# A change to a kernel

A Trainium2 kernel in Tile for eight cores. Each change is traced through the code before it is run; then its result is given, and at the end why.

## The inputs

From the reference program:

~~~python
kernel_name = 'mk_seq_postln_d1_jaxref_r8_7f67aa'
~~~

The reference program's inputs, by name, type and shape, before any split over the cores:

~~~text
L0_attn_X: bfloat16 [1, 1024, 256]
L0_attn_W_in: bfloat16 [768, 256]
L0_attn_b_in: bfloat16 [768]
L0_attn_W_out: bfloat16 [256, 256]
L0_attn_b_out: bfloat16 [256]
L0_ffn_gate_w: bfloat16 [256, 8]
L0_ffn_fc1_w: bfloat16 [8, 256, 256]
L0_ffn_fc1_b: bfloat16 [8, 256]
L0_ffn_fc2_w: bfloat16 [8, 256, 256]
L0_ffn_fc2_b: bfloat16 [8, 256]
L0_ffn_alpha: bfloat16 [8]
~~~

## The kernel

This version passes the check below.

~~~python
import numpy as np
import ml_dtypes
import concourse.bass as bass
from concourse import mybir
BF = mybir.dt.bfloat16
F32 = mybir.dt.float32
U32 = mybir.dt.uint32
ALU = mybir.AluOpType
ACTF = mybir.ActivationFunctionType
AX = mybir.AxisListType
GROUPS = [list(range(8))]
T, D, E = 128, 256, 8
def input_shard_spec():
    return {"L0_attn_X": (None, ("core_a", "core_b", "hbm"), None)}
def _rope_tables():
    rot = 128
    inv = 1.0 / 10000.0 ** (np.arange(0, rot, 2, dtype=np.float64) / rot)
    ang = np.repeat(np.arange(1024, dtype=np.float64)[:, None] * inv[None, :], 2, axis=1)
    sign = np.where(np.arange(rot) % 2 == 0, -1.0, 1.0)
    cos, sin = np.cos(ang), np.sin(ang) * sign
    tab = np.zeros((8, 128, 4, 128))
    for r in range(8):
        rows = slice(r * 128, (r + 1) * 128)
        tab[r, :, 0], tab[r, :, 1] = sin[rows], cos[rows]
        tab[r, :, 2], tab[r, :, 3] = sin[rows].T, cos[rows].T
    return tab.astype(ml_dtypes.bfloat16)
def _selector():
    return np.repeat(np.eye(16), 128, axis=1).astype(ml_dtypes.bfloat16)
def kernel(tc, ins, outs):
    nc = tc.nc
    with tc.sbuf_pool(name="sb", bufs=1) as sb, tc.psum_pool(name="ps", bufs=1) as pp, tc.manual_schedule():
        _body(tc, nc, ins, outs[0], sb, pp)
def _body(tc, nc, ins, out, sb, pp):
    x = ins["L0_attn_X"]
    w_in, w_out = ins["L0_attn_W_in"], ins["L0_attn_W_out"]
    tab_d = nc.inline_tensor(_rope_tables(), name="rope_tab")
    sel_d = nc.inline_tensor(_selector(), name="sel_tab")
    mm = nc.tensor.matmul
    act = nc.scalar.activation
    ve, gp, sp, sc = nc.vector, nc.gpsimd, nc.sync, nc.scalar
    def st(shape, dt, name):
        return sb.tile(shape, dt, name=name)
    def bank(name):
        return pp.tile([128, 512], F32, name=name, tag="bank", bufs=7)
    xs = st([128, D], BF, "xs")
    wk = st([128, 2, 256], BF, "wk")
    wv = st([128, 2, 256], BF, "wv")
    wq = st([128, 2, 256], BF, "wq")
    wo = st([128, 2, 256], BF, "wo")
    tab = st([128, 4, 128], BF, "tab")
    brow = st([1, 3, 384], BF, "brow")
    bocol = st([128, 2], BF, "bocol")
    gw = st([128, 2, 8], BF, "gw")
    alp = st([128, 8], BF, "alp")
    b1 = st([16, 128], BF, "b1")
    b2 = st([8, 256], BF, "b2")
    sel = st([16, 2048], BF, "sel")
    w1 = [st([128, 2, 2, 256], BF, "w1_%d" % j) for j in range(4)]
    w2 = [st([128, 2, 2, 256], BF, "w2_%d" % j) for j in range(4)]
    both = st([128, 256], BF, "both")
    swp, idn = both[:, 0:128], both[:, 128:256]
    cen = st([128, 2, 256], BF, "cen")
    ones = st([1, 128], BF, "ones")
    eps = st([128, 1], F32, "eps")
    iota8 = st([128, 8], F32, "iota8")
    zero = st([128, 128], BF, "zero")
    dummy = st([128, 1], F32, "dummy")
    sc.dma_start(out=xs[:], in_=x[0])
    sp.dma_start(out=wk[:], in_=w_in[256:512].rearrange("(j p) d -> p j d", p=128))
    sc.dma_start(out=wv[:], in_=w_in[512:768].rearrange("(j p) d -> p j d", p=128))
    sp.dma_start(out=wq[:], in_=w_in[0:256].rearrange("(j p) d -> p j d", p=128))
    pid = sp.partition_id()
    sp.dma_start(out=tab[:], in_=tab_d[bass.ds(pid, 1)].rearrange("o p a f -> (o p) a f"))
    sp.dma_start(out=wo[:], in_=w_out[:, :].rearrange("(j p) d -> p j d", p=128))
    def load_w1(j):
        sp.dma_start(out=w1[j][:], in_=ins["L0_ffn_fc1_w"][2 * j:2 * j + 2].rearrange("e (k p) i -> p e k i", p=128))
    def load_w2(j):
        return sp.dma_start(out=w2[j][:], in_=ins["L0_ffn_fc2_w"][2 * j:2 * j + 2].rearrange("e (k p) i -> p e k i", p=128))
    load_w1(0)
    load_w1(1)
    sp.dma_start(out=b1[:], in_=ins["L0_ffn_fc1_b"].rearrange("e (h p) -> (e h) p", p=128))
    sp.dma_start(out=gw[:], in_=ins["L0_ffn_gate_w"].rearrange("(k p) e -> p k e", p=128))
    load_w1(2)
    load_w1(3)
    sp.dma_start(out=alp[:], in_=ins["L0_ffn_alpha"].rearrange("(o e) -> o e", o=1).broadcast_to([128, 8]))
    sp.dma_start(out=b2[:], in_=ins["L0_ffn_fc2_b"][:, :])
    ve.memset(zero[:], 0.0)
    ve.memset(eps[:], 1e-5)
    ve.memset(ones[:], 1.0)
    gp.dma_start(out=brow[:, :, 128:384], in_=ins["L0_attn_b_in"].rearrange("(o c e) -> o c e", o=1, c=3))
    gp.affine_select(out=idn, in_=zero[:], compare_op=ALU.not_equal, fill=1.0, base=0, pattern=[[-1, 128]], channel_multiplier=1)
    idn2 = idn.rearrange("p (i c) -> p i c", c=2)
    swp2 = swp.rearrange("p (i c) -> p i c", c=2)
    ve.tensor_copy(swp2[:, :, 0:1], idn2[:, :, 1:2])
    ve.tensor_copy(swp2[:, :, 1:2], idn2[:, :, 0:1])
    gp.memset(cen[:], -1.0 / 256)
    act(dummy[:], eps[:], ACTF.Sqrt)
    tot = pp.tile([128, 512], F32, name="tot", tag="tot", bufs=1)
    def warm(n, cols=128):
        for _ in range(n):
            mm(tot[:, 0:cols], zero[:], zero[:, 0:cols], start=True, stop=True)
    warm(16)
    xT = st([128, 2, 128], BF, "xT")
    p_xt = bank("p_xt")
    for k in range(2):
        mm(p_xt[:, k * 128:(k + 1) * 128], xs[:, k * 128:(k + 1) * 128], idn, start=True, stop=True)
    ve.tensor_copy(xT[:, 0, :], p_xt[:, 0:128])
    sc.copy(xT[:, 1, :], p_xt[:, 128:256])
    warm(4)
    kT = st([128, 2, 384], BF, "kT")
    vT = st([128, 2, 256], BF, "vT")
    p_k0 = bank("p_k0")
    for k in range(2):
        mm(p_k0[:, k * 256:(k + 1) * 256], wk[:, 0, k * 128:(k + 1) * 128], both[:], start=True, stop=True)
    p_k1 = bank("p_k1")
    for k in range(2):
        mm(p_k1[:, k * 128:(k + 1) * 128], wk[:, 1, k * 128:(k + 1) * 128], idn, start=True, stop=True)
    ve.tensor_copy(kT[:, 0, 0:256], p_k0[:, 0:256])
    sc.copy(kT[:, 1, 0:256], p_k0[:, 256:512])
    sc.copy(kT[:, :, 256:384], p_k1[:, 0:256].rearrange("p (k e) -> p k e", k=2))
    p_v = bank("p_v")
    for k in range(2):
        for j in range(2):
            mm(p_v[:, k * 256 + j * 128:k * 256 + (j + 1) * 128], wv[:, j, k * 128:(k + 1) * 128], idn, start=True, stop=True)
    ve.tensor_copy(vT[:, 0, :], p_v[:, 0:256])
    sc.copy(vT[:, 1, :], p_v[:, 256:512])
    for j in (1, 0):
        src = brow[:, j, 128:256].rearrange("o (i c) -> o i c", c=2)
        dst = brow[:, j, 0:128].rearrange("o (i c) -> o i c", c=2)
        gp.tensor_copy(dst[:, :, 0:1], src[:, :, 1:2])
        gp.tensor_copy(dst[:, :, 1:2], src[:, :, 0:1])
    gp.tensor_tensor(cen[:, 0, 0:128], cen[:, 0, 0:128], idn, op=ALU.add)
    gp.tensor_tensor(cen[:, 1, 128:256], cen[:, 1, 128:256], idn, op=ALU.add)
    gp.dma_start(out=bocol[:], in_=ins["L0_attn_b_out"].rearrange("(j p) -> p j", p=128))
    gp.dma_start(out=sel[:], in_=sel_d[:, :])
    for e in range(E):
        gp.memset(iota8[:, e:e + 1], float(e))
    pk = bank("pk")
    pv = bank("pv")
    mm(pk[:, 0:384], ones[:], brow[:, 1, :], start=True, stop=False)
    mm(pv[:, 0:256], ones[:], brow[:, 2, 128:384], start=True, stop=False)
    for k in range(2):
        mm(pk[:, 0:384], xT[:, k, :], kT[:, k, :], start=False, stop=(k == 1))
    for k in range(2):
        mm(pv[:, 0:256], xT[:, k, :], vT[:, k, :], start=False, stop=(k == 1))
    ksq = st([128, 256], F32, "ksq")
    n2 = st([128, 1], F32, "n2")
    nrm = st([128, 1], F32, "nrm")
    nrm2 = st([128, 1], F32, "nrm2")
    rnb = st([128, 1], BF, "rnb")
    vs = st([128, 128], BF, "vs")
    g = st([128, 2, 128], BF, "g")
    pr = st([128, 2, 128], BF, "pr")
    pr2 = st([128, 128], BF, "pr2")
    act(ksq[:], pk[:, 128:384], ACTF.Square, accum_out=n2[:])
    ve.tensor_tensor(g[:].rearrange("p a f -> p (a f)"), pk[:, 0:256], tab[:, 0:2, :].rearrange("p a f -> p (a f)"), op=ALU.mult)
    sc.copy(vs[:], pv[:, 128:256])
    act(nrm[:], n2[:], ACTF.Sqrt)
    ve.tensor_tensor(pr[:], g[:], pv[:, None, 0:128].to_broadcast([128, 2, 128]), op=ALU.mult)
    ve.tensor_scalar(nrm2[:], nrm[:], 1e-12, None, op0=ALU.max)
    ve.tensor_tensor(pr2[:], pk[:, 256:384], vs[:], op=ALU.mult)
    with nc.allow_low_precision(reason="matmul operand"):
        ve.reciprocal(rnb[:], nrm2[:])
    qT = st([128, 2, 384], BF, "qT")
    woT = st([128, 2, 256], BF, "woT")
    p_q0 = bank("p_q0")
    for k in range(2):
        mm(p_q0[:, k * 256:(k + 1) * 256], wq[:, 0, k * 128:(k + 1) * 128], both[:], start=True, stop=True)
    p_q1 = bank("p_q1")
    for k in range(2):
        mm(p_q1[:, k * 128:(k + 1) * 128], wq[:, 1, k * 128:(k + 1) * 128], idn, start=True, stop=True)
    p_wo = bank("p_wo")
    for k in range(2):
        for j in range(2):
            mm(p_wo[:, k * 256:(k + 1) * 256], wo[:, j, k * 128:(k + 1) * 128], cen[:, j, :], start=(j == 0), stop=(j == 1))
    pa = bank("pa")
    mm(pa[:, 0:1], pr[:, 0, :], rnb[:], start=True, stop=False)
    mm(pa[:, 0:1], pr[:, 1, :], rnb[:], start=False, stop=True)
    mm(pa[:, 1:2], pr2[:], rnb[:], start=True, stop=True)
    a_loc = st([128, 2], F32, "a_loc")
    a_all = st([128, 8, 2], F32, "a_all")
    a_sum = st([128, 2], F32, "a_sum")
    a_cp = ve.tensor_copy(a_loc[:], pa[:, 0:2])
    with tc.collective(replica_groups=GROUPS, shared_outs=[a_all[:]], sems=1) as cc:
        (recv,) = cc.sems
        n = cc.remote_dma_broadcast_einops(a_all[:], a_loc[:], remote_sem=recv, repeat="R p f -> S p R f")
        cc.wait_inc(recv, n, acquire=[a_all[:]])
    for j in range(4):
        d = load_w2(j)
        tc.add_manual_dep(d.ins, a_cp.ins.name, mybir.DependencyInfo(mybir.DependencyClass.Sync, mybir.DependencyReason.DATA), reason="keep the queues free for the exchange")
    sc.copy(qT[:, :, 0:256], p_q0[:].rearrange("p (k e) -> p k e", k=2))
    sc.copy(qT[:, :, 256:384], p_q1[:, 0:256].rearrange("p (k e) -> p k e", k=2))
    sc.copy(woT[:].rearrange("p k e -> p (k e)"), p_wo[:])
    pq = bank("pq")
    for c in range(3):
        o = pq[:, c * 128:(c + 1) * 128]
        mm(o, brow[:, 0, c * 128:(c + 1) * 128], ones[:], start=True, stop=False)
        for k in range(2):
            mm(o, qT[:, k, c * 128:(c + 1) * 128], xT[:, k, :], start=False, stop=(k == 1))
    qg = st([128, 2, 128], BF, "qg")
    qr = st([128, 2, 128], BF, "qr")
    yT = st([128, 2, 128], BF, "yT")
    ve.tensor_tensor(qg[:].rearrange("p a f -> p (a f)"), pq[:, 0:256], tab[:, 2:4, :].rearrange("p a f -> p (a f)"), op=ALU.mult)
    sc.copy(qr[:, 1, :], pq[:, 256:384])
    ve.tensor_tensor(qr[:, 0, :], qg[:, 0, :], qg[:, 1, :], op=ALU.add)
    xb = st([128, 2, 128], BF, "xb")
    for k in range(2):
        gp.tensor_copy(xb[:, k, :], bocol[:, k:k + 1].to_broadcast([128, 128]))
    pre = bank("pre")
    for k in range(2):
        mm(pre[:, 0:256], xT[:, k, :], cen[:, k, :], start=(k == 0), stop=False)
        mm(pre[:, 0:256], xT[:, k, :], cen[:, k, :], start=False, stop=False)
        mm(pre[:, 0:256], xb[:, k, :], cen[:, k, :], start=False, stop=False)
    hs = []
    for j in range(4):
        h = bank("h%d" % j)
        hs.append(h)
        mm(h[:], b1[:], sel[:, j * 512:(j + 1) * 512], start=True, stop=True)
    warm(6)
    ve.reduce_sum(a_sum[:], a_all[:].rearrange("p r f -> p f r"), axis=AX.X)
    for k in range(2):
        ve.tensor_scalar(yT[:, k, :], qr[:, k, :], a_sum[:, k:k + 1], None, op0=ALU.mult)
        mm(pre[:, 0:256], yT[:, k, :], woT[:, k, :], start=False, stop=(k == 1))
    warm(12)
    sq = st([128, 256], F32, "sq")
    ss = st([128, 1], F32, "ss")
    sd = st([128, 1], F32, "sd")
    rs = st([128, 1], F32, "rs")
    preb = st([128, 256], BF, "preb")
    dg = st([128, 128], BF, "dg")
    x1 = st([128, 256], F32, "x1")
    act(sq[:], pre[:, 0:256], ACTF.Square, accum_out=ss[:])
    ve.tensor_copy(preb[:], pre[:, 0:256])
    act(sd[:], ss[:], ACTF.Sqrt, scale=1.0 / 256, bias=eps[:])
    act(dummy[:], eps[:], ACTF.Gelu)
    ve.reciprocal(rs[:], sd[:])
    ve.tensor_scalar(dg[:], idn, rs[:], None, op0=ALU.mult)
    px = bank("px")
    for k in range(2):
        mm(px[:, k * 128:(k + 1) * 128], preb[:, k * 128:(k + 1) * 128], dg[:], start=True, stop=True)
    x1T = st([128, 2, 128], BF, "x1T")
    ve.tensor_copy(x1T[:, 0, :], px[:, 0:128])
    ve.tensor_copy(x1T[:, 1, :], px[:, 128:256])
    act(x1[:], pre[:, 0:256], ACTF.Copy, scale=rs[:])
    warm(4)
    pg = bank("pg")
    for k in range(2):
        mm(pg[:, 0:8], x1T[:, k, :], gw[:, k, :], start=(k == 0), stop=(k == 1))
    m8 = st([128, 8], F32, "m8")
    mi = st([128, 8], U32, "mi")
    nm = st([128, 1], F32, "nm")
    th = st([128, 8], F32, "th")
    k1 = st([128, 8], F32, "k1")
    k2 = st([128, 8], F32, "k2")
    ka = st([128, 8], F32, "ka")
    ah = st([128, 8], F32, "ah")
    cmb = st([128, 8], F32, "cmb")
    cmbb = st([128, 8], BF, "cmbb")
    cT = st([8, 128], BF, "cT")
    ve.max(m8[:], pg[:, 0:8])
    ve.tensor_scalar(ah[:], alp[:], 0.5, None, op0=ALU.mult)
    ve.tensor_scalar(nm[:], m8[:, 0:1], m8[:, 1:2], -0.5, op0=ALU.add, op1=ALU.mult)
    ve.max_index(mi[:], m8[:], pg[:, 0:8])
    act(th[:], pg[:, 0:8], ACTF.Tanh, bias=nm[:])
    ve.tensor_scalar(k1[:], iota8[:], mi[:, 0:1], None, op0=ALU.is_equal)
    ve.scalar_tensor_tensor(k2[:], iota8[:], mi[:, 1:2], k1[:], op0=ALU.is_equal, op1=ALU.add)
    ve.tensor_tensor(ka[:], k2[:], ah[:], op=ALU.mult)
    ve.scalar_tensor_tensor(cmb[:], th[:], 1.0, ka[:], op0=ALU.add, op1=ALU.mult)
    ve.tensor_copy(cmbb[:], cmb[:])
    hT = [st([128, 512], BF, "hT%d" % j) for j in range(4)]
    def fc1(j):
        for g_ in range(4):
            e2, half = g_ // 2, g_ % 2
            for k in range(2):
                mm(hs[j][:, g_ * 128:(g_ + 1) * 128], w1[j][:, e2, k, half * 128:(half + 1) * 128], x1T[:, k, :],
                   start=False, stop=True, skip_group_check=True)
        act(hT[j][:], hs[j][:], ACTF.Gelu)
    ys = {}
    def fc2(e):
        y = ys[e] = bank("y%d" % e)
        for half in range(2):
            o = (e % 2) * 256 + half * 128
            mm(y[:, 0:256], hT[e // 2][:, o:o + 128], w2[e // 2][:, e % 2, half, :], start=(half == 0), stop=(half == 1))
    acc = [st([128, 256], F32, "acc%d" % i) for i in range(2)]
    state = [x1, 0]
    def add_dve(e):
        o = acc[state[1] % 2]
        ve.scalar_tensor_tensor(o[:], ys[e][:, 0:256], cmb[:, e:e + 1], state[0][:], op0=ALU.mult, op1=ALU.add)
        state[0] = o
        state[1] += 1
    zs = {}
    def scale_act(e):
        zs[e] = st([128, 256], BF, "z%d" % e)
        act(zs[e][:], ys[e][:, 0:256], ACTF.Copy, scale=cmb[:, e:e + 1])
    def add_pe(e, stop):
        mm(tot[:, 0:256], idn, zs[e][:], start=False, stop=stop)
    fc1(0)
    fc1(1)
    fc1(2)
    fc2(0)
    fc1(3)
    pc = bank("pc")
    mm(pc[0:8, 0:128], cmbb[:], idn, start=True, stop=True)
    fc2(1)
    add_dve(0)
    add_dve(1)
    sc.copy(cT[:], pc[0:8, 0:128])
    fc2(2)
    mm(tot[:, 0:256], cT[:], b2[:], start=True, stop=False)
    fc2(3)
    add_dve(2)
    add_dve(3)
    fc2(4)
    fc2(5)
    scale_act(5)
    add_dve(4)
    fc2(6)
    scale_act(6)
    fc2(7)
    scale_act(7)
    act(dummy[:], eps[:], ACTF.Sqrt)
    add_pe(5, False)
    add_pe(6, False)
    add_pe(7, True)
    fin = st([128, 256], F32, "fin")
    ve.tensor_tensor(fin[:], tot[:, 0:256], state[0][:], op=ALU.add)
    bs = st([128, 6], F32, "bs")
    mv = st([128, 2], F32, "mv")
    sd2 = st([128, 1], F32, "sd2")
    rs2 = st([128, 1], F32, "rs2")
    yo = st([128, 256], BF, "yo")
    ya = st([128, 8, 256], BF, "ya")
    ve.bn_stats(bs[:], fin[:])
    ve.bn_aggr(mv[:], bs[:])
    act(sd2[:], mv[:, 1:2], ACTF.Sqrt, bias=eps[:])
    ve.reciprocal(rs2[:], sd2[:])
    ve.tensor_scalar(yo[:], fin[:], mv[:, 0:1], rs2[:], op0=ALU.subtract, op1=ALU.mult)
    with tc.collective(replica_groups=GROUPS, shared_outs=[ya[:]], sems=1) as cc:
        (recv,) = cc.sems
        n = cc.remote_dma_broadcast_einops(ya[:], yo[:], remote_sem=recv, repeat="R p f -> S p R f")
        cc.wait_inc(recv, n, acquire=[ya[:]])
    sp.dma_start(out=out[0].rearrange("(r p) f -> p r f", p=128), in_=ya[:])
~~~

## The check

Each version is built for the chip and then run in the instruction-level simulator with its race detector on. The run must end, and the outputs must be finite and agree with the reference within bounds. A version can fail by a data race, a semaphore race, a deadlock, NaN or inf, wrong values, a read of memory that it has not written, or a refusal by the build. The simulator fills memory that was never written with NaN and refuses most reads of bytes that still belong to an earlier tile. Tile gives a tile its slot at its first write; tiles of one tag take their slots in the order in which the code first writes them, while other ready work may be reordered; a deadlock over slots is found when the kernel is built. The race detector takes semaphore waits and drains, with what follows from them, as order. Queue order serves between TensorE's matmuls and transposes, except in the row-tile case below; on another engine it does not order a compute instruction's write after an earlier compute instruction's read, whatever the distance. It also counts as data races, when nothing orders them, two engines on one PSUM bank and 32-partition quadrant, reads included; two matmuls from different row tiles of one tiling mode into one bank and quadrant; and two Pool instructions in which different Q7 cores both read or both write the same 16 partitions, the cores being counted from each operand's start partition. A wait on an engine's compute instruction covers its earlier compute instructions. Most reads of SBUF or PSUM bytes last written under another tensor's name are refused, padding included.

## Change 1, to the kernel above

~~~diff
--- before.py
+++ after.py
@@ -2,6 +2,7 @@
 import ml_dtypes
 import concourse.bass as bass
 from concourse import mybir
+from concourse.replica_groups import PhysicalAddress, get_dma_mask_from_physical, logical_to_physical_core_id
 BF = mybir.dt.bfloat16
 F32 = mybir.dt.float32
 U32 = mybir.dt.uint32
@@ -40,15 +41,18 @@
     ve, gp, sp, sc = nc.vector, nc.gpsimd, nc.sync, nc.scalar
     def st(shape, dt, name):
         return sb.tile(shape, dt, name=name)
-    def bank(name):
-        return pp.tile([128, 512], F32, name=name, tag="bank", bufs=7)
+    def bank(i, name):
+        return pp.tile([128, 512], F32, name=name, tag="b%d" % i, bufs=1)
+    def pair(shape, name):
+        return [st(shape, BF, "%s%d" % (name, k)) for k in range(2)]
     xs = st([128, D], BF, "xs")
     wk = st([128, 2, 256], BF, "wk")
     wv = st([128, 2, 256], BF, "wv")
     wq = st([128, 2, 256], BF, "wq")
     wo = st([128, 2, 256], BF, "wo")
     tab = st([128, 4, 128], BF, "tab")
-    brow = st([1, 3, 384], BF, "brow")
+    brow = st([1, 3, 256], BF, "brow")
+    bqs = st([1, 128], BF, "bqs")
     bocol = st([128, 2], BF, "bocol")
     gw = st([128, 2, 8], BF, "gw")
     alp = st([128, 8], BF, "alp")
@@ -60,120 +64,104 @@
     both = st([128, 256], BF, "both")
     swp, idn = both[:, 0:128], both[:, 128:256]
     cen = st([128, 2, 256], BF, "cen")
+    cen2 = st([128, 2, 256], BF, "cen2")
     ones = st([1, 128], BF, "ones")
-    eps = st([128, 1], F32, "eps")
     iota8 = st([128, 8], F32, "iota8")
-    zero = st([128, 128], BF, "zero")
+    zero = st([128, 512], BF, "zero")
     dummy = st([128, 1], F32, "dummy")
+    ya = st([128, 8, 256], BF, "ya")
+    sp.dma_start(out=wk[:], in_=w_in[256:512].rearrange("(j p) d -> p j d", p=128))
     sc.dma_start(out=xs[:], in_=x[0])
-    sp.dma_start(out=wk[:], in_=w_in[256:512].rearrange("(j p) d -> p j d", p=128))
+    pid = sp.partition_id()
     sc.dma_start(out=wv[:], in_=w_in[512:768].rearrange("(j p) d -> p j d", p=128))
-    sp.dma_start(out=wq[:], in_=w_in[0:256].rearrange("(j p) d -> p j d", p=128))
-    pid = sp.partition_id()
     sp.dma_start(out=tab[:], in_=tab_d[bass.ds(pid, 1)].rearrange("o p a f -> (o p) a f"))
+    sc.dma_start(out=wq[:], in_=w_in[0:256].rearrange("(j p) d -> p j d", p=128))
     sp.dma_start(out=wo[:], in_=w_out[:, :].rearrange("(j p) d -> p j d", p=128))
     def load_w1(j):
         sp.dma_start(out=w1[j][:], in_=ins["L0_ffn_fc1_w"][2 * j:2 * j + 2].rearrange("e (k p) i -> p e k i", p=128))
     def load_w2(j):
         return sp.dma_start(out=w2[j][:], in_=ins["L0_ffn_fc2_w"][2 * j:2 * j + 2].rearrange("e (k p) i -> p e k i", p=128))
+    sp.dma_start(out=gw[:], in_=ins["L0_ffn_gate_w"].rearrange("(k p) e -> p k e", p=128))
     load_w1(0)
     load_w1(1)
     sp.dma_start(out=b1[:], in_=ins["L0_ffn_fc1_b"].rearrange("e (h p) -> (e h) p", p=128))
-    sp.dma_start(out=gw[:], in_=ins["L0_ffn_gate_w"].rearrange("(k p) e -> p k e", p=128))
     load_w1(2)
     load_w1(3)
     sp.dma_start(out=alp[:], in_=ins["L0_ffn_alpha"].rearrange("(o e) -> o e", o=1).broadcast_to([128, 8]))
     sp.dma_start(out=b2[:], in_=ins["L0_ffn_fc2_b"][:, :])
     ve.memset(zero[:], 0.0)
-    ve.memset(eps[:], 1e-5)
     ve.memset(ones[:], 1.0)
-    gp.dma_start(out=brow[:, :, 128:384], in_=ins["L0_attn_b_in"].rearrange("(o c e) -> o c e", o=1, c=3))
-    gp.affine_select(out=idn, in_=zero[:], compare_op=ALU.not_equal, fill=1.0, base=0, pattern=[[-1, 128]], channel_multiplier=1)
+    ve.memset(dummy[:], 0.0)
+    act(dummy[:], dummy[:], ACTF.Gelu)
+    gp.dma_start(out=brow[:], in_=ins["L0_attn_b_in"].rearrange("(o c e) -> o c e", o=1, c=3))
+    gp.affine_select(out=idn, in_=zero[:, 0:128], compare_op=ALU.not_equal, fill=1.0, base=0, pattern=[[-1, 128]], channel_multiplier=1)
     idn2 = idn.rearrange("p (i c) -> p i c", c=2)
     swp2 = swp.rearrange("p (i c) -> p i c", c=2)
     ve.tensor_copy(swp2[:, :, 0:1], idn2[:, :, 1:2])
     ve.tensor_copy(swp2[:, :, 1:2], idn2[:, :, 0:1])
     gp.memset(cen[:], -1.0 / 256)
-    act(dummy[:], eps[:], ACTF.Sqrt)
+    gp.tensor_tensor(cen[:, 0, 0:128], cen[:, 0, 0:128], idn, op=ALU.add)
+    gp.tensor_tensor(cen[:, 1, 128:256], cen[:, 1, 128:256], idn, op=ALU.add)
+    gp.dma_start(out=bocol[:], in_=ins["L0_attn_b_out"].rearrange("(j p) -> p j", p=128))
+    bq2 = brow[:, 0, 0:128].rearrange("o (i c) -> o i c", c=2)
+    bqs2 = bqs[:].rearrange("o (i c) -> o i c", c=2)
+    gp.tensor_copy(bqs2[:, :, 0:1], bq2[:, :, 1:2])
+    gp.tensor_copy(bqs2[:, :, 1:2], bq2[:, :, 0:1])
     tot = pp.tile([128, 512], F32, name="tot", tag="tot", bufs=1)
     def warm(n, cols=128):
         for _ in range(n):
-            mm(tot[:, 0:cols], zero[:], zero[:, 0:cols], start=True, stop=True)
-    warm(16)
-    xT = st([128, 2, 128], BF, "xT")
-    p_xt = bank("p_xt")
-    for k in range(2):
-        mm(p_xt[:, k * 128:(k + 1) * 128], xs[:, k * 128:(k + 1) * 128], idn, start=True, stop=True)
-    ve.tensor_copy(xT[:, 0, :], p_xt[:, 0:128])
-    sc.copy(xT[:, 1, :], p_xt[:, 128:256])
-    warm(4)
-    kT = st([128, 2, 384], BF, "kT")
-    vT = st([128, 2, 256], BF, "vT")
-    p_k0 = bank("p_k0")
-    for k in range(2):
-        mm(p_k0[:, k * 256:(k + 1) * 256], wk[:, 0, k * 128:(k + 1) * 128], both[:], start=True, stop=True)
-    p_k1 = bank("p_k1")
-    for k in range(2):
-        mm(p_k1[:, k * 128:(k + 1) * 128], wk[:, 1, k * 128:(k + 1) * 128], idn, start=True, stop=True)
-    ve.tensor_copy(kT[:, 0, 0:256], p_k0[:, 0:256])
-    sc.copy(kT[:, 1, 0:256], p_k0[:, 256:512])
-    sc.copy(kT[:, :, 256:384], p_k1[:, 0:256].rearrange("p (k e) -> p k e", k=2))
-    p_v = bank("p_v")
-    for k in range(2):
-        for j in range(2):
-            mm(p_v[:, k * 256 + j * 128:k * 256 + (j + 1) * 128], wv[:, j, k * 128:(k + 1) * 128], idn, start=True, stop=True)
-    ve.tensor_copy(vT[:, 0, :], p_v[:, 0:256])
-    sc.copy(vT[:, 1, :], p_v[:, 256:512])
-    for j in (1, 0):
-        src = brow[:, j, 128:256].rearrange("o (i c) -> o i c", c=2)
-        dst = brow[:, j, 0:128].rearrange("o (i c) -> o i c", c=2)
-        gp.tensor_copy(dst[:, :, 0:1], src[:, :, 1:2])
-        gp.tensor_copy(dst[:, :, 1:2], src[:, :, 0:1])
-    gp.tensor_tensor(cen[:, 0, 0:128], cen[:, 0, 0:128], idn, op=ALU.add)
-    gp.tensor_tensor(cen[:, 1, 128:256], cen[:, 1, 128:256], idn, op=ALU.add)
-    gp.dma_start(out=bocol[:], in_=ins["L0_attn_b_out"].rearrange("(j p) -> p j", p=128))
-    gp.dma_start(out=sel[:], in_=sel_d[:, :])
-    for e in range(E):
-        gp.memset(iota8[:, e:e + 1], float(e))
-    pk = bank("pk")
-    pv = bank("pv")
-    mm(pk[:, 0:384], ones[:], brow[:, 1, :], start=True, stop=False)
-    mm(pv[:, 0:256], ones[:], brow[:, 2, 128:384], start=True, stop=False)
-    for k in range(2):
-        mm(pk[:, 0:384], xT[:, k, :], kT[:, k, :], start=False, stop=(k == 1))
-    for k in range(2):
-        mm(pv[:, 0:256], xT[:, k, :], vT[:, k, :], start=False, stop=(k == 1))
+            mm(tot[:, 0:cols], zero[:, 0:128], zero[:, 0:cols], start=True, stop=True)
+    kT, xT, vT = pair([128, 256], "kT"), pair([128, 128], "xT"), pair([128, 256], "vT")
+    warm(18)
+    pkT = [bank(k, "pkT%d" % k) for k in range(2)]
+    for k in range(2):
+        for j in range(2):
+            mm(pkT[k][:, j * 128:(j + 1) * 128], wk[:, j, k * 128:(k + 1) * 128], idn, start=True, stop=True)
+    ve.tensor_copy(kT[0][:], pkT[0][:, 0:256])
+    sc.copy(kT[1][:], pkT[1][:, 0:256])
+    pxT = [bank(2 + k, "pxT%d" % k) for k in range(2)]
+    for k in range(2):
+        mm(pxT[k][:, 0:128], xs[:, k * 128:(k + 1) * 128], idn, start=True, stop=True)
+    ve.tensor_copy(xT[0][:], pxT[0][:, 0:128])
+    sc.copy(xT[1][:], pxT[1][:, 0:128])
+    pvT = [bank(4 + k, "pvT%d" % k) for k in range(2)]
+    for k in range(2):
+        for j in range(2):
+            mm(pvT[k][:, j * 128:(j + 1) * 128], wv[:, j, k * 128:(k + 1) * 128], idn, start=True, stop=True)
+    ve.tensor_copy(vT[0][:], pvT[0][:, 0:256])
+    sc.copy(vT[1][:], pvT[1][:, 0:256])
+    pk, pk2, pv = bank(6, "pk"), bank(0, "pk2"), bank(2, "pv")
+    for p_, c, w_ in ((pk, 1, kT), (pk2, 1, kT), (pv, 2, vT)):
+        mm(p_[:, 0:256], ones[:], brow[:, c, :], start=True, stop=False)
+        for k in range(2):
+            mm(p_[:, 0:256], xT[k][:], w_[k][:], start=False, stop=(k == 1))
     ksq = st([128, 256], F32, "ksq")
     n2 = st([128, 1], F32, "n2")
-    nrm = st([128, 1], F32, "nrm")
-    nrm2 = st([128, 1], F32, "nrm2")
     rnb = st([128, 1], BF, "rnb")
-    vs = st([128, 128], BF, "vs")
     g = st([128, 2, 128], BF, "g")
     pr = st([128, 2, 128], BF, "pr")
     pr2 = st([128, 128], BF, "pr2")
-    act(ksq[:], pk[:, 128:384], ACTF.Square, accum_out=n2[:])
-    ve.tensor_tensor(g[:].rearrange("p a f -> p (a f)"), pk[:, 0:256], tab[:, 0:2, :].rearrange("p a f -> p (a f)"), op=ALU.mult)
-    sc.copy(vs[:], pv[:, 128:256])
-    act(nrm[:], n2[:], ACTF.Sqrt)
+    act(ksq[:], pk[:, 0:256], ACTF.Square, accum_out=n2[:])
+    with nc.allow_low_precision(reason="matmul operand"):
+        gp.tensor_scalar(rnb[:], n2[:], 1e-24, -0.5, op0=ALU.max, op1=ALU.pow)
+    sin2 = tab[:, 0, :].rearrange("p (i c) -> p i c", c=2)
+    k2v = pk2[:, 0:128].rearrange("p (i c) -> p i c", c=2)
+    g2v = g[:, 0, :].rearrange("p (i c) -> p i c", c=2)
+    ve.tensor_tensor(g[:, 1, :], pk2[:, 0:128], tab[:, 1, :], op=ALU.mult)
+    for c in range(2):
+        ve.tensor_tensor(g2v[:, :, c:c + 1], k2v[:, :, 1 - c:2 - c], sin2[:, :, c:c + 1], op=ALU.mult)
     ve.tensor_tensor(pr[:], g[:], pv[:, None, 0:128].to_broadcast([128, 2, 128]), op=ALU.mult)
-    ve.tensor_scalar(nrm2[:], nrm[:], 1e-12, None, op0=ALU.max)
-    ve.tensor_tensor(pr2[:], pk[:, 256:384], vs[:], op=ALU.mult)
-    with nc.allow_low_precision(reason="matmul operand"):
-        ve.reciprocal(rnb[:], nrm2[:])
-    qT = st([128, 2, 384], BF, "qT")
-    woT = st([128, 2, 256], BF, "woT")
-    p_q0 = bank("p_q0")
-    for k in range(2):
-        mm(p_q0[:, k * 256:(k + 1) * 256], wq[:, 0, k * 128:(k + 1) * 128], both[:], start=True, stop=True)
-    p_q1 = bank("p_q1")
-    for k in range(2):
-        mm(p_q1[:, k * 128:(k + 1) * 128], wq[:, 1, k * 128:(k + 1) * 128], idn, start=True, stop=True)
-    p_wo = bank("p_wo")
-    for k in range(2):
-        for j in range(2):
-            mm(p_wo[:, k * 256:(k + 1) * 256], wo[:, j, k * 128:(k + 1) * 128], cen[:, j, :], start=(j == 0), stop=(j == 1))
-    pa = bank("pa")
+    ve.tensor_tensor(pr2[:], pk2[:, 128:256], pv[:, 128:256], op=ALU.mult)
+    qT, woT = pair([128, 384], "qT"), pair([128, 256], "woT")
+    pqT = [bank(1 + 2 * k, "pqT%d" % k) for k in range(2)]
+    for k in range(2):
+        mm(pqT[k][:, 0:256], wq[:, 0, k * 128:(k + 1) * 128], both[:], start=True, stop=True)
+        mm(pqT[k][:, 256:384], wq[:, 1, k * 128:(k + 1) * 128], idn, start=True, stop=True)
+    pwo = [bank(4 + k, "pwo%d" % k) for k in range(2)]
+    for k in range(2):
+        for j in range(2):
+            mm(pwo[k][:, 0:256], wo[:, j, k * 128:(k + 1) * 128], cen[:, j, :], start=(j == 0), stop=(j == 1))
+    pa = bank(6, "pa")
     mm(pa[:, 0:1], pr[:, 0, :], rnb[:], start=True, stop=False)
     mm(pa[:, 0:1], pr[:, 1, :], rnb[:], start=False, stop=True)
     mm(pa[:, 1:2], pr2[:], rnb[:], start=True, stop=True)
@@ -188,155 +176,163 @@
     for j in range(4):
         d = load_w2(j)
         tc.add_manual_dep(d.ins, a_cp.ins.name, mybir.DependencyInfo(mybir.DependencyClass.Sync, mybir.DependencyReason.DATA), reason="keep the queues free for the exchange")
-    sc.copy(qT[:, :, 0:256], p_q0[:].rearrange("p (k e) -> p k e", k=2))
-    sc.copy(qT[:, :, 256:384], p_q1[:, 0:256].rearrange("p (k e) -> p k e", k=2))
-    sc.copy(woT[:].rearrange("p k e -> p (k e)"), p_wo[:])
-    pq = bank("pq")
+    sc.copy(qT[0][:], pqT[0][:, 0:384])
+    sc.copy(qT[1][:], pqT[1][:, 0:384])
+    sc.copy(woT[0][:], pwo[0][:, 0:256])
+    ve.tensor_copy(woT[1][:], pwo[1][:, 0:256])
+    gp.dma_start(out=sel[:], in_=sel_d[:, :])
+    xb = st([128, 2, 128], BF, "xb")
+    for k in range(2):
+        gp.tensor_copy(xb[:, k, :], bocol[:, k:k + 1].to_broadcast([128, 128]))
+    gp.memset(ya[:], 0.0)
+    for e in range(E):
+        gp.memset(iota8[:, e:e + 1], float(e))
+    cgw = st([128, 2, 8], BF, "cgw")
+    cgw2 = st([128, 2, 8], BF, "cgw2")
+    w2g = st([128, 2, 8], BF, "w2g")
+    ah = st([128, 8], F32, "ah")
+    pcg, pwg = bank(2, "pcg"), bank(3, "pwg")
+    ve.tensor_scalar(cen2[:], cen[:], 2.0, None, op0=ALU.mult)
+    for o in range(2):
+        for j in range(2):
+            mm(pcg[:, o * 8:(o + 1) * 8], cen[:, j, o * 128:(o + 1) * 128], gw[:, j, :], start=(j == 0), stop=(j == 1))
+    ve.tensor_copy(cgw[:].rearrange("p a f -> p (a f)"), pcg[:, 0:16])
+    ve.tensor_scalar(cgw2[:], cgw[:], 2.0, None, op0=ALU.mult)
+    ve.tensor_scalar(ah[:], alp[:], 0.5, None, op0=ALU.mult)
+    pq = bank(0, "pq")
     for c in range(3):
         o = pq[:, c * 128:(c + 1) * 128]
-        mm(o, brow[:, 0, c * 128:(c + 1) * 128], ones[:], start=True, stop=False)
+        mm(o, (bqs[:], brow[:, 0, 0:128], brow[:, 0, 128:256])[c], ones[:], start=True, stop=False)
         for k in range(2):
-            mm(o, qT[:, k, c * 128:(c + 1) * 128], xT[:, k, :], start=False, stop=(k == 1))
+            mm(o, qT[k][:, c * 128:(c + 1) * 128], xT[k][:], start=False, stop=(k == 1))
+    for k in range(2):
+        for j in range(2):
+            mm(pwg[:, k * 8:(k + 1) * 8], wo[:, j, k * 128:(k + 1) * 128], cgw[:, j, :], start=(j == 0), stop=(j == 1))
     qg = st([128, 2, 128], BF, "qg")
     qr = st([128, 2, 128], BF, "qr")
     yT = st([128, 2, 128], BF, "yT")
     ve.tensor_tensor(qg[:].rearrange("p a f -> p (a f)"), pq[:, 0:256], tab[:, 2:4, :].rearrange("p a f -> p (a f)"), op=ALU.mult)
-    sc.copy(qr[:, 1, :], pq[:, 256:384])
+    ve.tensor_copy(qr[:, 1, :], pq[:, 256:384])
     ve.tensor_tensor(qr[:, 0, :], qg[:, 0, :], qg[:, 1, :], op=ALU.add)
-    xb = st([128, 2, 128], BF, "xb")
-    for k in range(2):
-        gp.tensor_copy(xb[:, k, :], bocol[:, k:k + 1].to_broadcast([128, 128]))
-    pre = bank("pre")
-    for k in range(2):
-        mm(pre[:, 0:256], xT[:, k, :], cen[:, k, :], start=(k == 0), stop=False)
-        mm(pre[:, 0:256], xT[:, k, :], cen[:, k, :], start=False, stop=False)
+    sc.copy(w2g[:].rearrange("p a f -> p (a f)"), pwg[:, 0:16])
+    pre, pg = bank(1, "pre"), bank(2, "pg")
+    for k in range(2):
+        mm(pre[:, 0:256], xT[k][:], cen2[:, k, :], start=(k == 0), stop=False)
         mm(pre[:, 0:256], xb[:, k, :], cen[:, k, :], start=False, stop=False)
+    for k in range(2):
+        mm(pg[:, 0:8], xT[k][:], cgw2[:, k, :], start=(k == 0), stop=False)
+        mm(pg[:, 0:8], xb[:, k, :], cgw[:, k, :], start=False, stop=False)
     hs = []
-    for j in range(4):
-        h = bank("h%d" % j)
+    def prefill(j, b):
+        h = bank(b, "h%d" % j)
         hs.append(h)
         mm(h[:], b1[:], sel[:, j * 512:(j + 1) * 512], start=True, stop=True)
-    warm(6)
+    prefill(0, 4)
+    prefill(1, 5)
+    prefill(2, 6)
+    warm(4)
     ve.reduce_sum(a_sum[:], a_all[:].rearrange("p r f -> p f r"), axis=AX.X)
     for k in range(2):
         ve.tensor_scalar(yT[:, k, :], qr[:, k, :], a_sum[:, k:k + 1], None, op0=ALU.mult)
-        mm(pre[:, 0:256], yT[:, k, :], woT[:, k, :], start=False, stop=(k == 1))
-    warm(12)
+        mm(pre[:, 0:256], yT[:, k, :], woT[k][:], start=False, stop=(k == 1))
+    for k in range(2):
+        mm(pg[:, 0:8], yT[:, k, :], w2g[:, k, :], start=False, stop=(k == 1))
+    warm(10)
     sq = st([128, 256], F32, "sq")
-    ss = st([128, 1], F32, "ss")
-    sd = st([128, 1], F32, "sd")
+    var = st([128, 1], F32, "var")
     rs = st([128, 1], F32, "rs")
     preb = st([128, 256], BF, "preb")
     dg = st([128, 128], BF, "dg")
-    x1 = st([128, 256], F32, "x1")
-    act(sq[:], pre[:, 0:256], ACTF.Square, accum_out=ss[:])
-    ve.tensor_copy(preb[:], pre[:, 0:256])
-    act(sd[:], ss[:], ACTF.Sqrt, scale=1.0 / 256, bias=eps[:])
-    act(dummy[:], eps[:], ACTF.Gelu)
-    ve.reciprocal(rs[:], sd[:])
-    ve.tensor_scalar(dg[:], idn, rs[:], None, op0=ALU.mult)
-    px = bank("px")
-    for k in range(2):
-        mm(px[:, k * 128:(k + 1) * 128], preb[:, k * 128:(k + 1) * 128], dg[:], start=True, stop=True)
-    x1T = st([128, 2, 128], BF, "x1T")
-    ve.tensor_copy(x1T[:, 0, :], px[:, 0:128])
-    ve.tensor_copy(x1T[:, 1, :], px[:, 128:256])
-    act(x1[:], pre[:, 0:256], ACTF.Copy, scale=rs[:])
-    warm(4)
-    pg = bank("pg")
-    for k in range(2):
-        mm(pg[:, 0:8], x1T[:, k, :], gw[:, k, :], start=(k == 0), stop=(k == 1))
     m8 = st([128, 8], F32, "m8")
     mi = st([128, 8], U32, "mi")
     nm = st([128, 1], F32, "nm")
+    ld = st([128, 8], F32, "ld")
     th = st([128, 8], F32, "th")
     k1 = st([128, 8], F32, "k1")
     k2 = st([128, 8], F32, "k2")
     ka = st([128, 8], F32, "ka")
-    ah = st([128, 8], F32, "ah")
-    cmb = st([128, 8], F32, "cmb")
-    cmbb = st([128, 8], BF, "cmbb")
+    cmb = st([128, 8], BF, "cmb")
     cT = st([8, 128], BF, "cT")
+    act(sq[:], pre[:, 0:256], ACTF.Square, scale=1.0 / 16, accum_out=var[:])
+    gp.tensor_scalar(rs[:], var[:], 1e-5, -0.5, op0=ALU.add, op1=ALU.pow)
     ve.max(m8[:], pg[:, 0:8])
-    ve.tensor_scalar(ah[:], alp[:], 0.5, None, op0=ALU.mult)
-    ve.tensor_scalar(nm[:], m8[:, 0:1], m8[:, 1:2], -0.5, op0=ALU.add, op1=ALU.mult)
     ve.max_index(mi[:], m8[:], pg[:, 0:8])
-    act(th[:], pg[:, 0:8], ACTF.Tanh, bias=nm[:])
+    ve.tensor_scalar(nm[:], m8[:, 0:1], m8[:, 1:2], 0.5, op0=ALU.add, op1=ALU.mult)
     ve.tensor_scalar(k1[:], iota8[:], mi[:, 0:1], None, op0=ALU.is_equal)
+    ve.tensor_scalar(ld[:], pg[:, 0:8], nm[:], None, op0=ALU.subtract)
+    ve.tensor_copy(preb[:], pre[:, 0:256])
     ve.scalar_tensor_tensor(k2[:], iota8[:], mi[:, 1:2], k1[:], op0=ALU.is_equal, op1=ALU.add)
     ve.tensor_tensor(ka[:], k2[:], ah[:], op=ALU.mult)
+    ve.tensor_scalar(dg[:], idn, rs[:], None, op0=ALU.mult)
+    act(th[:], ld[:], ACTF.Tanh, scale=rs[:])
     ve.scalar_tensor_tensor(cmb[:], th[:], 1.0, ka[:], op0=ALU.add, op1=ALU.mult)
-    ve.tensor_copy(cmbb[:], cmb[:])
+    prefill(3, 1)
+    x1T = pair([128, 128], "x1T")
+    px = [bank(3 * k, "px%d" % k) for k in range(2)]
+    for k in range(2):
+        mm(px[k][:, 0:128], preb[:, k * 128:(k + 1) * 128], dg[:], start=True, stop=True)
+    ve.tensor_copy(x1T[0][:], px[0][:, 0:128])
+    sc.copy(x1T[1][:], px[1][:, 0:128])
+    mm(tot[:, 0:256], dg[:], preb[:], start=True, stop=False)
     hT = [st([128, 512], BF, "hT%d" % j) for j in range(4)]
+    hc = [st([128, 512], BF, "hc%d" % j) for j in range(4)]
+    cbs = {}
     def fc1(j):
         for g_ in range(4):
             e2, half = g_ // 2, g_ % 2
             for k in range(2):
-                mm(hs[j][:, g_ * 128:(g_ + 1) * 128], w1[j][:, e2, k, half * 128:(half + 1) * 128], x1T[:, k, :],
+                mm(hs[j][:, g_ * 128:(g_ + 1) * 128], w1[j][:, e2, k, half * 128:(half + 1) * 128], x1T[k][:],
                    start=False, stop=True, skip_group_check=True)
         act(hT[j][:], hs[j][:], ACTF.Gelu)
-    ys = {}
-    def fc2(e):
-        y = ys[e] = bank("y%d" % e)
-        for half in range(2):
-            o = (e % 2) * 256 + half * 128
-            mm(y[:, 0:256], hT[e // 2][:, o:o + 128], w2[e // 2][:, e % 2, half, :], start=(half == 0), stop=(half == 1))
-    acc = [st([128, 256], F32, "acc%d" % i) for i in range(2)]
-    state = [x1, 0]
-    def add_dve(e):
-        o = acc[state[1] % 2]
-        ve.scalar_tensor_tensor(o[:], ys[e][:, 0:256], cmb[:, e:e + 1], state[0][:], op0=ALU.mult, op1=ALU.add)
-        state[0] = o
-        state[1] += 1
-    zs = {}
-    def scale_act(e):
-        zs[e] = st([128, 256], BF, "z%d" % e)
-        act(zs[e][:], ys[e][:, 0:256], ACTF.Copy, scale=cmb[:, e:e + 1])
-    def add_pe(e, stop):
-        mm(tot[:, 0:256], idn, zs[e][:], start=False, stop=stop)
+    def spread(i, b):
+        cb = cbs[i] = bank(b, "cb%d" % i)
+        for e in range(4):
+            mm(cb[:, e * 128:(e + 1) * 128], cmb[:, 4 * i + e:4 * i + e + 1].to_broadcast([128, 128]), idn, start=True, stop=True)
+    def scale(j):
+        c = cbs[j // 2][:, (j % 2) * 256:(j % 2) * 256 + 256].rearrange("p (e t) -> p e t", e=2)
+        ve.tensor_tensor(hc[j][:].rearrange("p (e h t) -> p e h t", e=2, h=2), hT[j][:].rearrange("p (e h t) -> p e h t", e=2, h=2),
+                         c[:, :, None, :].to_broadcast([128, 2, 2, 128]), op=ALU.mult)
+    def fc2(j):
+        for g_ in range(4):
+            mm(tot[:, 0:256], hc[j][:, g_ * 128:(g_ + 1) * 128], w2[j][:, g_ // 2, g_ % 2, :], start=False, stop=(j == 3 and g_ == 3))
+    spread(0, 2)
     fc1(0)
     fc1(1)
+    spread(1, 0)
+    pc = bank(3, "pc")
+    mm(pc[0:8, 0:128], cmb[:], idn, start=True, stop=True)
+    scale(0)
     fc1(2)
+    scale(1)
+    fc1(3)
+    ve.tensor_copy(cT[:], pc[0:8, 0:128])
     fc2(0)
-    fc1(3)
-    pc = bank("pc")
-    mm(pc[0:8, 0:128], cmbb[:], idn, start=True, stop=True)
+    scale(2)
     fc2(1)
-    add_dve(0)
-    add_dve(1)
-    sc.copy(cT[:], pc[0:8, 0:128])
+    mm(tot[:, 0:256], cT[:], b2[:], start=False, stop=False)
+    scale(3)
     fc2(2)
-    mm(tot[:, 0:256], cT[:], b2[:], start=True, stop=False)
     fc2(3)
-    add_dve(2)
-    add_dve(3)
-    fc2(4)
-    fc2(5)
-    scale_act(5)
-    add_dve(4)
-    fc2(6)
-    scale_act(6)
-    fc2(7)
-    scale_act(7)
-    act(dummy[:], eps[:], ACTF.Sqrt)
-    add_pe(5, False)
-    add_pe(6, False)
-    add_pe(7, True)
-    fin = st([128, 256], F32, "fin")
-    ve.tensor_tensor(fin[:], tot[:, 0:256], state[0][:], op=ALU.add)
     bs = st([128, 6], F32, "bs")
     mv = st([128, 2], F32, "mv")
-    sd2 = st([128, 1], F32, "sd2")
     rs2 = st([128, 1], F32, "rs2")
+    ctr = st([128, 256], F32, "ctr")
     yo = st([128, 256], BF, "yo")
-    ya = st([128, 8, 256], BF, "ya")
-    ve.bn_stats(bs[:], fin[:])
+    ve.bn_stats(bs[:], tot[:, 0:256])
     ve.bn_aggr(mv[:], bs[:])
-    act(sd2[:], mv[:, 1:2], ACTF.Sqrt, bias=eps[:])
-    ve.reciprocal(rs2[:], sd2[:])
-    ve.tensor_scalar(yo[:], fin[:], mv[:, 0:1], rs2[:], op0=ALU.subtract, op1=ALU.mult)
+    gp.tensor_scalar(rs2[:], mv[:, 1:2], 1e-5, -0.5, op0=ALU.add, op1=ALU.pow)
+    ve.tensor_scalar(ctr[:], tot[:, 0:256], mv[:, 0:1], None, op0=ALU.subtract)
+    ve.tensor_scalar(yo[:], ctr[:], rs2[:], None, op0=ALU.mult)
     with tc.collective(replica_groups=GROUPS, shared_outs=[ya[:]], sems=1) as cc:
         (recv,) = cc.sems
-        n = cc.remote_dma_broadcast_einops(ya[:], yo[:], remote_sem=recv, repeat="R p f -> S p R f")
-        cc.wait_inc(recv, n, acquire=[ya[:]])
+        for arm in tc.SwitchCoreId([mybir.EngineType.Pool]):
+            rank = arm.logical % 8
+            def mask_from(r):
+                src = logical_to_physical_core_id(arm.logical - rank + r, arm.node_id_4)
+                return get_dma_mask_from_physical(src, dst)
+            dst = logical_to_physical_core_id(arm.logical - rank, arm.node_id_4)
+            pa_ = PhysicalAddress.from_phys(dst)
+            cc.remote_dma(ya[:, rank, :], yo[:], remote_sem=recv, pid=pa_.pnc, routing_id=pa_.rid, dma_engine_mask=mask_from(rank))
+            if rank == 0:
+                cc.wait_inc(recv, sum(bin(mask_from(r)).count("1") for r in range(8)), acquire=[ya[:]])
     sp.dma_start(out=out[0].rearrange("(r p) f -> p r f", p=128), in_=ya[:])
~~~

### Trace

1. Hunks, in order.
   - Imports: three helpers for physical core addresses.
   - `bank(i, name)`: one tag of seven buffers becomes tags b0 to b6 with `bufs=1`, beside `tot`.
   - `brow` shrinks to [1,3,256]. `bqs`, `cen2`, a wider `zero` and an early `ya` appear; `eps` goes.
   - Loads are reordered, and the `cen` fixes move earlier on Pool.
   - K, x, V and q transposes go to separate banks. `pk2` is a second copy of K, `vs` is removed, and `rnb` is computed by Pool `pow`.
   - After the first exchange: `sel` load, `xb`, `gp.memset(ya)`, `iota8`; new `cgw`, `cgw2`, `w2g`, `pcg`, `pwg`.
   - Gate logits accumulate from x, bias and y before normalisation.
   - Experts: gate weights spread into PSUM, `hc` scaled, everything accumulated in `tot`.
   - Final exchange: each rank sends only to rank 0 through `SwitchCoreId`, and only rank 0 calls `wait_inc`.

2. Banks. Eight one-bank tiles fill 16 KiB per partition exactly. First-write order per tag:
   - b0: pkT0, pk2, pq, px0, cb1.
   - b1: pkT1, pqT0, pre, h3.
   - b2: pxT0, pv, pcg, pg, cb0.
   - b3: pxT1, pqT1, pwg, px1, pc.
   - b4: pvT0, pwo0, h0.
   - b5: pvT1, pwo1, h1.
   - b6: pk, pa, h2.

   Does any first write wait for a reader that needs later TensorE work? `pk2` waits for the `kT[0]` copy, and `pa` for the Square on `pk`. `h2` waits for `a_cp`, which follows the `pa` matmuls. `h3` waits for Square and `preb` on `pre`, both fed by finished matmuls. `px1` waits for the `w2g` copy, `cb0` for max, max_index and `ld` on `pg`, and `pc` for the `x1T[1]` copy. Each reader comes earlier in the code and needs only earlier matmuls, so no slot cycle is found.

3. Does a `start=True` damage an open group? `pcg` takes columns 0:8 for o=0, finishes them, then starts 8:16. The clear removes bits and leaves data. `pwg`, `pqT`, `pq` and `pa` are also sequential. `pre` and `pg` are open together but on b1 and b2. `warm(10)` writes `tot` before `mm(tot[:, 0:256], dg[:], preb[:], start=True, stop=False)`, and nothing restarts `tot` after that. Each prefill starts all 512 columns and fc1 adds to them. Sums hold.

4. K path. `act(ksq[:], pk[:, 0:256], ... accum_out=n2[:])` gives the squared norm in SBUF. Pool reads `n2`, not PSUM, so the GPSIMD rule holds. max(n2,1e-24)^-0.5 equals 1/max(norm,1e-12). The swapped K now comes from `k2v[:, :, 1 - c:2 - c]`: c=0 takes odd entries into even places and c=1 the reverse, which matches the old `swp` product.

5. The next lines replace the removed copy. Old: `sc.copy(vs[:], pv[:, 128:256])`, then `pr2` from `pk[:, 256:384]` and SBUF `vs`. New: `ve.tensor_tensor(pr2[:], pk2[:, 128:256], pv[:, 128:256], op=ALU.mult)`. Both inputs are tiles of `pp`, hence PSUM: b0 and b2. Are two PSUM tensors legal for VectorE? The Trainium skill's PSUM page says a VectorE instruction may take at most one tensor input from PSUM, and that the chip reads the second as zeros without an error. Neither operand is a pointer scalar, and the instruction is not one of the excepted match pairs. The neighbouring `pr` line has `g` in SBUF and only `pv` in PSUM, so it is legal.

   Followed on: with zeros for `pv`, `pr2` is 0 and `pa[:, 1:2]` is 0. Then `a_sum[:, 1]` is 0 on all ranks, and the k=1 half of `yT` vanishes from `pre` and `pg`. Either a check of the builder stops this operand pair or the value is wrong. The printed lines contain no such check, so which comes first is not shown.

6. Gate. `cgw` is C·gw and `w2g` is W_outᵀ·C·gw, while `pre` is 2x·C + b·C + y·W_outᵀC. So `pg` equals pre·gw, and `scale=rs[:]` supplies the missing normalisation inside Tanh. `nm` is now +0.5 times the sum and is subtracted, so the sign agrees. Positive `rs` keeps the top two. Extra bf16 rounding could move a near tie, but the original also rounded `x1T`. The algebra holds.

7. Variance: Square with scale 1/16 accumulates sum/256, then (var+1e-5)^-0.5 on Pool. The operands are SBUF fp32.

8. Experts. `spread` uses a stationary operand of step 0, and out[m,t] = cmb[t,e] on every partition. `cb` holds 4 experts × 128. `scale(0)` takes columns 0:256 of cb0, `scale(1)` 256:512, `scale(2)` 0:256 of cb1, `scale(3)` 256:512. hT blocks are (e h t), matching `w2[j][:, g_ // 2, g_ % 2, :]`. One PSUM input each (`c`). The last matmul is j=3, g_=3. `bn_stats` reads `tot` after it, and the residual is in `tot` from the `dg` matmul.

9. Two engines on one bank: `pre` is read by ACT and VectorE, and Tile serialises a same-bank pair within a tensor. `pk` and `pk2` are separate for the same reason. `px0` and `px1` have one reader each. No unordered pair is found.

10. Last exchange. Could a peer's write into rank 0's `ya` meet `gp.memset(ya[:], 0.0)`? `ya` is listed in `shared_outs`; collectives have ready signals that peers wait for, and the memset precedes the collective as a tracked write to `ya`. `dst` is always the group's first core, `mask_from(r)` is called after `dst` is bound, and rank 0 waits for the sum of eight masks' bit counts while each sender uses its own mask. Senders and waiter agree. Other ranks have no `wait_inc` and receive no remote increment on `recv`.

11. Ranks 1 to 7 store zeros to `out`, apart from anything their own tracking names. Whether the check compares their copies is not printed. The memset shows that unwritten bytes are not read there. This remains a second risk of wrong values.

12. Weighing. Banks, sums, gate algebra and semaphore counts close. The operand pair in step 5 breaks a stated VectorE rule on every core and every schedule, and it is met before the exchange of step 10. A refusal of the illegal operand is the most likely form, with wrong values next. A pass would need both the builder and the simulator to accept the pair as ordinary inputs. Forecast: the build refuses the `pr2` instruction.

Verdict before the run: the build refuses it (chance of passing: 33 in 100).

### Result

The version was refused by the build.

~~~text
AssertionError: tensor_scalar on nc.gpsimd: op0=max and op1=pow must each be one of bypass, add, subtract, mult, max, min, is_equal, is_gt, is_ge, is_le, is_lt, the Pool engine's TENSOR_SCALAR op set (neuron-cc: NCC_IXCG966 "Instruction engine check failed (Pool)"; a bit-vector op pair is a Vector-engine-only form there, NCC_IBIR766). not_equal and the bit-vector ops run on nc.vector.tensor_scalar; divide, pow, mod and abs_max on neither engine's tensor_scalar
~~~

## Trying a fix

The build stops at a `gp.tensor_scalar` with op0=max and op1=pow. Only the `rnb` line has that pair; the change put it in place of Sqrt, max and `ve.reciprocal`. The message says that `pow` runs on neither engine's `tensor_scalar`, so moving the line to VectorE would not help. Steps 4 and 7 checked the algebra, not the op set. `rs` and `rs2` make the same slip with add and pow. A repair has to supply all three inverse roots from supported instructions: a ScalarE Sqrt followed by `ve.reciprocal`, with an `eps` tile as bias for the two variances. Separately, step 5 found the `pr2` line, where `pk2` and `pv` are both PSUM inputs; an SBUF copy `vs` cures that without touching the new banks.

~~~diff
--- before.py
+++ after.py
@@ -67,4 +67,5 @@
     cen2 = st([128, 2, 256], BF, "cen2")
     ones = st([1, 128], BF, "ones")
+    eps = st([128, 1], F32, "eps")
     iota8 = st([128, 8], F32, "iota8")
     zero = st([128, 512], BF, "zero")
@@ -92,4 +93,5 @@
     ve.memset(zero[:], 0.0)
     ve.memset(ones[:], 1.0)
+    ve.memset(eps[:], 1e-5)
     ve.memset(dummy[:], 0.0)
     act(dummy[:], dummy[:], ACTF.Gelu)
@@ -143,6 +145,12 @@
     pr2 = st([128, 128], BF, "pr2")
     act(ksq[:], pk[:, 0:256], ACTF.Square, accum_out=n2[:])
+    nrm = st([128, 1], F32, "nrm")
+    nrm2 = st([128, 1], F32, "nrm2")
+    vs = st([128, 128], BF, "vs")
+    act(nrm[:], n2[:], ACTF.Sqrt)
+    sc.copy(vs[:], pv[:, 128:256])
+    ve.tensor_scalar(nrm2[:], nrm[:], 1e-12, None, op0=ALU.max)
     with nc.allow_low_precision(reason="matmul operand"):
-        gp.tensor_scalar(rnb[:], n2[:], 1e-24, -0.5, op0=ALU.max, op1=ALU.pow)
+        ve.reciprocal(rnb[:], nrm2[:])
     sin2 = tab[:, 0, :].rearrange("p (i c) -> p i c", c=2)
     k2v = pk2[:, 0:128].rearrange("p (i c) -> p i c", c=2)
@@ -152,5 +160,5 @@
         ve.tensor_tensor(g2v[:, :, c:c + 1], k2v[:, :, 1 - c:2 - c], sin2[:, :, c:c + 1], op=ALU.mult)
     ve.tensor_tensor(pr[:], g[:], pv[:, None, 0:128].to_broadcast([128, 2, 128]), op=ALU.mult)
-    ve.tensor_tensor(pr2[:], pk2[:, 128:256], pv[:, 128:256], op=ALU.mult)
+    ve.tensor_tensor(pr2[:], pk2[:, 128:256], vs[:], op=ALU.mult)
     qT, woT = pair([128, 384], "qT"), pair([128, 256], "woT")
     pqT = [bank(1 + 2 * k, "pqT%d" % k) for k in range(2)]
@@ -255,5 +263,6 @@
     cT = st([8, 128], BF, "cT")
     act(sq[:], pre[:, 0:256], ACTF.Square, scale=1.0 / 16, accum_out=var[:])
-    gp.tensor_scalar(rs[:], var[:], 1e-5, -0.5, op0=ALU.add, op1=ALU.pow)
+    sd = st([128, 1], F32, "sd")
+    act(sd[:], var[:], ACTF.Sqrt, bias=eps[:])
     ve.max(m8[:], pg[:, 0:8])
     ve.max_index(mi[:], m8[:], pg[:, 0:8])
@@ -264,4 +273,5 @@
     ve.scalar_tensor_tensor(k2[:], iota8[:], mi[:, 1:2], k1[:], op0=ALU.is_equal, op1=ALU.add)
     ve.tensor_tensor(ka[:], k2[:], ah[:], op=ALU.mult)
+    ve.reciprocal(rs[:], sd[:])
     ve.tensor_scalar(dg[:], idn, rs[:], None, op0=ALU.mult)
     act(th[:], ld[:], ACTF.Tanh, scale=rs[:])
@@ -321,6 +331,8 @@
     ve.bn_stats(bs[:], tot[:, 0:256])
     ve.bn_aggr(mv[:], bs[:])
-    gp.tensor_scalar(rs2[:], mv[:, 1:2], 1e-5, -0.5, op0=ALU.add, op1=ALU.pow)
+    sd2 = st([128, 1], F32, "sd2")
+    act(sd2[:], mv[:, 1:2], ACTF.Sqrt, bias=eps[:])
     ve.tensor_scalar(ctr[:], tot[:, 0:256], mv[:, 0:1], None, op0=ALU.subtract)
+    ve.reciprocal(rs2[:], sd2[:])
     ve.tensor_scalar(yo[:], ctr[:], rs2[:], None, op0=ALU.mult)
     with tc.collective(replica_groups=GROUPS, shared_outs=[ya[:]], sems=1) as cc:
~~~

No `pow` is left, and the replacements are instruction forms that the passing kernel already used, with each result written before its first reader. The new tiles take little SBUF, no PSUM slot changes hands, and `vs` leaves `pr2` one PSUM input. What the early refusal may have hidden is the larger risk: the step-0 stationary operand in `spread`, the four-dimensional product in `scale`, and the rank-0 exchange with its counts and zero copies. A pass is somewhat more likely than not. Chance of passing: 64 in 100.

The patched version passed the check.

The run confirms that the patched version builds and agrees with the reference, the rank-0 exchange included; it was not run on a chip. The patch cures the refusal: no `pow` is left. It gives up the inverse roots on Pool, putting Sqrt back on ScalarE between Square, Gelu and Tanh, and also the removal of `vs` and `eps`. The `vs` hunk was never run alone, so its need is not proven by a run.

## Why change 1 failed

The deciding rule comes from the message: the op set of an engine's `tensor_scalar` is fixed, and `pow` belongs to neither engine's. Before the change, ScalarE's Sqrt and `ve.reciprocal` formed all three inverse roots, so no instruction needed a power. The PSUM rule of step 5 stands beside it, and `vs` in SBUF kept `pr2` within it; how the build or the simulator meets that pair alone is not run.

On a chip. The build refuses this version, so no program exists and nothing reaches a chip.

The trace in hindsight. The refusal came by another cause than the one forecast. Step 5 rested on the two PSUM inputs of `pr2`, a fault by the PSUM page that the patched version also removes, reading `vs[:]`.

Step 4 has the arithmetic right in "max(n2,1e-24)^-0.5 equals 1/max(norm,1e-12)", but it never asks whether Pool has the op. Step 7 has the same gap with "The operands are SBUF fp32", which checks memory and dtype only, and the `rs2` line got no check. Step 12 is false in "the build refuses the `pr2` instruction": the refused one writes `rnb`.

Step 11's doubt about zeros on ranks 1 to 7 is settled for the check: the patched version leaves the memset and the exchange unchanged and passes.

To carry over. When a change moves arithmetic to another engine or fuses two ops into one `tensor_scalar`, check each of `op0` and `op1` against that engine's set for that instruction, besides operand memory and dtype.
